# Gated state-space scan, then Hadamard-rotated ternary-weight gated feed-forward layer

A Trainium2 kernel in raw Bass, and a series of changes to it. Each change is traced through the code, then its result is given.

The kernel gives each engine its own hand-written instruction stream, and counting semaphores order the streams against each other. The outer loop runs k over `B + 1` = 5 passes of `STEPS` = 8 steps: batch k goes through the scan, batch k + 1 through its projections, and batch k - 1 through the feed-forward part. Each scan step handles two states: ScalarE makes `decay`, GpSimd makes `drive`, VectorE scans and multiplies by C, and TensorE transposes and sums the products in `PY`, with rings of four buffers between them. PSUM banks 0 to 3 serve the scan, while banks 4 to 7 are shared in turn by the projections, the one-time weight transposes and the feed-forward matmuls. Loads raise their semaphores by 16 each, and `Chain` objects make an engine wait on its own earlier instruction where the next one reads its result.

## The inputs

The reference program's inputs, by name, type and shape:

~~~text
x: float32 [4, 256, 256]
ctx_1024: float32 [4, 256, 128]
g_xattn: float32 [1]
g_ffn: float32 [1]
L0_xattn_in_proj_w: float32 [256, 128]
L0_xattn_conv_w: float32 [256, 4]
L0_xattn_conv_b: float32 [256]
L0_xattn_x_proj_w: float32 [40, 256]
L0_xattn_dt_proj_w: float32 [256, 8]
L0_xattn_dt_proj_b: float32 [256]
L0_xattn_A_log: float32 [256, 16]
L0_xattn_D: float32 [256]
L0_ffn_w_gate: float32 [1024, 256]
L0_ffn_w_up: float32 [1024, 256]
L0_ffn_w_down: float32 [256, 1024]
~~~

## The kernel

This version passes the check below. Parts that the changes do not touch are left out, as marked.

~~~python
import math
from contextlib import ExitStack
import concourse.bass as bass
from concourse import mybir
F32 = mybir.dt.float32
BF16 = mybir.dt.bfloat16
ALU = mybir.AluOpType
ACT = mybir.ActivationFunctionType
AX = mybir.AxisListType
P = 128
B, L, E = 4, 256, 256
DM, DS, DR, DC = 128, 16, 8, 4
I = 1024
HALF = E // P
LC = L // P
NI = I // P
NB = 2
STEPS = DS // NB
AHEAD = 3
RING = 4
LN_EPS = 1e-5
Q_EPS = 1e-5
QB = 128.0
MAGIC = 1.5 * 2.0 ** 23
DT0 = 96
class Chain:
    def __init__(self, sem, per_batch):
        self.sem, self.per_batch = sem, per_batch
    def begin(self, eng, batch):
        self.eng, self.base, self.count = eng, batch * self.per_batch, 0
        return self
    def __call__(self, ins):
        self.count += 1
        ins.then_inc(self.sem, 1)
        self.eng.wait_ge(self.sem, self.base + self.count)
    def end(self):
        assert self.count == self.per_batch, (self.count, self.per_batch)
def gated_ssm_ffn(nc, x, ctx_1024, g_xattn, g_ffn, in_proj_w, conv_w, conv_b, x_proj_w, dt_proj_w, dt_proj_b,
                  A_log, D, w_gate, w_up, w_down, ident, hadamard, out):
    stack = ExitStack()
    with stack:
        def sb(name, shape, dt=F32):
            return stack.enter_context(nc.sbuf_tensor(name, shape, dt))
        def sem(name):
            return stack.enter_context(nc.semaphore(name))
        xs = sb("xs", [P, B, LC, E])
        ctxs = sb("ctxs", [P, B, LC, DM])
        ctxT = sb("ctxT", [DM, B, L])
        id32 = sb("id32", [P, P])
        id16 = sb("id16", [P, P], BF16)
        had = sb("had", [P, P])
        sel = sb("sel", [3 * 2 * DS, 2 * DS], BF16)
        inw = sb("inw", [P, HALF, DM])
        inwT = sb("inwT", [DM, E])
        xpw = sb("xpw", [DT0 + DR, E])
        xpwT = sb("xpwT", [P, HALF, DT0 + DR])
        dtw = sb("dtw", [P, HALF, DT0 + DR])
        dtwT = sb("dtwT", [DT0 + DR, E])
        cw = sb("cw", [P, HALF, DC])
        cb = sb("cb", [P, HALF])
        dtb = sb("dtb", [P, HALF])
        dskip = sb("dskip", [P, HALF])
        alog = sb("alog", [P, HALF, DS])
        aneg = sb("aneg", [P, HALF, DS])
        gates = sb("gates", [P, 2])
        tg = sb("tg", [P, 2])
        onesf = sb("onesf", [P, P])
        eps_c = sb("eps_c", [P, 1])
        one_c = sb("one_c", [P, 1])
# ... lines 70 to 81 left out
        u = sb("u", [P, 2, HALF, L])
        bc3 = sb("bc3", [3 * 2 * DS, B, L], BF16)
        res1 = sb("res1", [3 * 2 * DS, L])
        mid = sb("mid", [3 * 2 * DS, L], BF16)
        dtlo = sb("dtlo", [DT0 + DR, L])
        spa = sb("spa", [P, HALF, L])
# ... lines 88 to 117 left out
        wT = sb("wT", [P, 3, 2 * I], BF16)
        hT = sb("hT", [P, LC, NI, P])
        wabs = hT[:].rearrange("p t a c -> p (t a c)")
        wsum = sb("wsum", [P, 3])
        wmean = sb("wmean", [P, 3])
        winv = sb("winv", [P, 3])
        wdeq = sb("wdeq", [P, 3])
        inter = wnat[:, 0].rearrange("p (t n) -> p t n", t=LC)
        hA = wnat[:, 1, 0:I]
        hB = wnat[:, 1, I:2 * I]
        hC = wnat[:, 2].rearrange("p (t n) -> p t n", t=LC)
        sg = wq[:, 0:2].rearrange("p m n -> p (m n)").bitcast(F32).rearrange("p (k n) -> p k n", k=4)
        am2 = sb("am2", [P, LC])
        inv2 = sb("inv2", [P, LC])
        sc2 = sb("sc2", [P, LC])
        dq2 = sb("dq2", [P, LC])
        tq = sb("tq", [P, I])
        q2 = wq[:, 2].rearrange("p (t n) -> p t n", t=LC)
        q2T = sb("q2T", [P, LC, NI, P], BF16)
        ot = sb("ot", [P, LC, E])
        bank = [stack.enter_context(nc.psum_tensor(f"bank{i}", [P, 512], F32)) for i in range(8)]
        PB, PC, PY = bank[0], (bank[1], bank[2]), bank[3]
        wgT = wT[:, 0].rearrange("p (h i) -> p h i", h=HALF)
        wuT = wT[:, 1].rearrange("p (h i) -> p h i", h=HALF)
        wdT = wT[:, 2].rearrange("p (a o) -> p a o", a=NI)
        ld_consts, ld_ctx0, ld_inw, ld_small, ld_ctx, ld_x, ld_id, ld_gate = (
            sem(n) for n in ("ld_consts", "ld_ctx0", "ld_inw", "ld_small", "ld_ctx", "ld_x", "ld_id", "ld_gate"))
        ld_conv, ld_w = sem("ld_conv"), [sem(f"ld_w{i}") for i in range(3)]
        zeroed, consts, decay_zeroed = sem("zeroed"), sem("consts"), sem("decay_zeroed")
        pe_setup, act_setup, dve_setup = sem("pe_setup"), sem("act_setup"), sem("dve_setup")
        act_gate, dve_aneg, dve_consts = sem("act_gate"), sem("dve_aneg"), sem("dve_consts")
        dve_stat1, act_r1, dve_r1 = sem("dve_stat1"), sem("act_r1"), sem("dve_r1")
        act_abs, pe_wsum, dve_winv, act_wt, dve_wq, pe_wT, dve_wT = (
            sem(n) for n in ("act_abs", "pe_wsum", "dve_winv", "act_wt", "dve_wq", "pe_wT", "dve_wT"))
        pe_B, act_B, act_decay, pool_drive, dve_scan, pe_C, dve_prod, pe_acc = (
            sem(n) for n in ("pe_B", "act_B", "act_decay", "pool_drive", "dve_scan", "pe_C", "dve_prod", "pe_acc"))
        pe_xin, act_tap, dve_conv, act_u, pe_xdbl, dve_split, act_dtlo, pe_draw = (
            sem(n) for n in ("pe_xin", "act_tap", "dve_conv", "act_u", "pe_xdbl", "dve_split", "act_dtlo", "pe_draw"))
        act_spread, act_sp, pool_delta, pool_du, dve_zn, act_sz, pe_szT, act_szT, pe_y, dve_x2 = (
            sem(n) for n in ("act_spread", "act_sp", "pool_delta", "pool_du", "dve_zn", "act_sz", "pe_szT", "act_szT",
                             "pe_y", "dve_x2"))
        dve_stat2, act_r2, dve_q, pe_qT, dve_qT, pe_gu, act_sg, dve_mul = (
            sem(n) for n in ("dve_stat2", "act_r2", "dve_q", "pe_qT", "dve_qT", "pe_gu", "act_sg", "dve_mul"))
        pool_h8, pe_tp, act_tp, pe_h, dve_sc, act_tq, dve_q2, pe_q2T, dve_q2T, pe_dn, dve_out = (
            sem(n) for n in ("pool_h8", "pe_tp", "act_tp", "pe_h", "dve_sc", "act_tq", "dve_q2", "pe_q2T", "dve_q2T",
                             "pe_dn", "dve_out"))
        stored = [sem(f"stored_{t}") for t in range(LC)]
        pool_front_link = Chain(sem("pool_front_link"), 3)
        pool_fold = sem("pool_fold")
        dve_tok = sem("dve_tok")
        dve_once = sem("dve_once")
        act_r2_link = Chain(sem("act_r2_link"), 1)
        act_sp_link = Chain(sem("act_sp_link"), 1)
        dve_conv_link = Chain(sem("dve_conv_link"), 4)
        dve_split_link = Chain(sem("dve_split_link"), 3)
        dve_x2_link = Chain(sem("dve_x2_link"), 1)
        dve_stat_link = Chain(sem("dve_stat_link"), 1)
        dve_ln_link = Chain(sem("dve_ln_link"), 10)
        dve_sc_link = Chain(sem("dve_sc_link"), 3)
        block = stack.enter_context(nc.Block())
        @block.sync
        def _(sp):
            rows = x_rows(x)
            cr = x_rows(ctx_1024)
            sp.dma_start(ctxs[:, 0], cr[0]).then_inc(ld_ctx0, 16)
            sp.dma_start(inw[:], in_proj_w.rearrange("(h p) d -> p h d", p=P)).then_inc(ld_inw, 16)
            for i in range(3):
                sp.dma_start(xpw[2 * DS * i:2 * DS * (i + 1), :], x_proj_w[DR:DR + 2 * DS, :]).then_inc(ld_small, 16)
            sp.dma_start(xpw[DT0:DT0 + DR, :], x_proj_w[0:DR, :]).then_inc(ld_small, 16)
            sp.wait_ge(zeroed, 1)
            sp.dma_start(dtw[:, :, DT0:DT0 + DR], dt_proj_w.rearrange("(h p) r -> p h r", p=P)).then_inc(ld_small, 16)
            for b in range(B):
                sp.dma_start(xs[:, b], rows[b]).then_inc(ld_x, 16)
            for b in range(1, B):
                sp.dma_start(ctxs[:, b], cr[b]).then_inc(ld_ctx, 16)
            sp.dma_start(had[:], hadamard).then_inc(ld_id, 16)
            for b in range(B):
                for t in range(LC):
                    sp.wait_ge(dve_out, LC * b + t + 1)
                    sp.dma_start(x_rows(out)[b][:, t], ot[:, t]).then_inc(stored[t], 16)
            for t in range(LC):
                sp.wait_ge(stored[t], 16 * B)
        @block.tensor
        def _(pe):
            def setup():
                pe.wait_ge(ld_consts, 16)
                pe.wait_ge(ld_ctx0, 16)
                for c in range(LC):
                    last = nc.tensor.transpose(bank[4][:, P * c:P * (c + 1)], ctxs[:, 0, c], id32[:])
                last.then_inc(pe_setup, 1)
                pe.wait_ge(ld_inw, 16)
                for h in range(HALF):
                    last = nc.tensor.transpose(bank[5][:, P * h:P * (h + 1)], inw[:, h], id32[:])
                last.then_inc(pe_setup, 1)
                pe.wait_ge(ld_small, 16 * 5)
                for h in range(HALF):
                    last = nc.tensor.transpose(bank[6][:, P * h:P * h + DT0 + DR], xpw[:, P * h:P * (h + 1)],
                                               id32[0:DT0 + DR, 0:DT0 + DR])
                last.then_inc(pe_setup, 1)
                for h in range(HALF):
                    last = nc.tensor.transpose(bank[7][0:DT0 + DR, P * h:P * (h + 1)], dtw[:, h], id32[:])
                last.then_inc(pe_setup, 1)
            def setup_late():
                pe.wait_ge(ld_ctx, 16 * (B - 1))
                for b in range(1, B):
                    for c in range(LC):
                        at = (b - 1) * L + P * c
                        last = nc.tensor.transpose(bank[1 + at // 512][:, at % 512:at % 512 + P], ctxs[:, b, c], id32[:])
                last.then_inc(pe_setup, 1)
            def B_rows(m):
                b, j = divmod(m, STEPS)
                pe.wait_ge(dve_split, b + 1)
                if m >= 1:
                    pe.wait_ge(act_B, m)
                for n in range(NB):
                    last = nc.tensor.matmul(PB[:, L * n:L * (n + 1)], row_pick(NB * j + n), bc3[:, b, :],
                                            start=True, stop=True)
                last.then_inc(pe_B, 1)
            def C_rows(m):
                b, j = divmod(m, STEPS)
                pe.wait_ge(dve_split, b + 1)
                if m >= 2:
                    pe.wait_ge(dve_prod, m - 1)
                if m < 2:
                    pe.wait_ge(act_setup, 5)
                for n in range(NB):
                    last = nc.tensor.matmul(PC[m % 2][:, L * n:L * (n + 1)], row_pick(DS + NB * j + n), bc3[:, b, :],
                                            start=True, stop=True)
                last.then_inc(pe_C, 1)
            def row_pick(r):
                return sel[:, r:r + 1].to_broadcast([3 * 2 * DS, P])
            def accumulate(g):
                b, j = divmod(g, STEPS)
                pe.wait_ge(dve_prod, g + 1)
                if j == 0 and b >= 1:
                    pe.wait_ge(dve_x2, b)
                for h in range(HALF):
                    for n in range(NB):
                        for c in range(LC):
                            last = nc.tensor.matmul(PY[:, E * c + P * h:E * c + P * (h + 1)],
                                                    prod[:, g % RING, h, n, P * c:P * (c + 1)], id32[:],
                                                    is_transpose=True, start=(j == 0 and h == n == c == 0), stop=False,
                                                    skip_group_check=True)
                last.then_inc(pe_acc, 1)
                if j == STEPS - 1:
                    pe.wait_ge(pool_du, b + 1)
                    for h in range(HALF):
                        for c in range(LC):
                            last = nc.tensor.matmul(PY[:, E * c + P * h:E * c + P * (h + 1)],
                                                    skip[:, b % 2, h, P * c:P * (c + 1)], id32[:],
                                                    is_transpose=True, start=False, stop=(h == HALF - 1 and c == LC - 1),
                                                    skip_group_check=True)
                    last.then_inc(pe_y, 1)
            def in_proj(n):
                if n == 0:
                    pe.wait_ge(act_setup, 4)
                elif n == 1:
                    pe.wait_ge(act_setup, 5)
                if n == 2:
                    pe.wait_ge(dve_wT, 6)
                if n >= 3:
                    pe.wait_ge(act_tq, LC * (n - 2))
                for h in range(HALF):
                    last = nc.tensor.matmul(bank[4][:, L * h:L * (h + 1)], inwT[:, P * h:P * (h + 1)], ctxT[:, n, :],
                                            start=True, stop=True)
                last.then_inc(pe_xin, 1)
            def x_dbl(n, f):
                pe.wait_ge(act_u, n + 1)
                if f >= 0:
                    pe.wait_ge(dve_mul, 4 * f + 4)
                for h in range(HALF):
                    last = nc.tensor.matmul(bank[4][0:DT0 + DR, 0:L], xpwT[:, h, :], u[:, n % 2, h, :],
                                            start=(h == 0), stop=(h == HALF - 1))
                last.then_inc(pe_xdbl, 1)
            def dt_proj(n, f):
                pe.wait_ge(act_dtlo, n + 1)
                if f >= 0:
                    pe.wait_ge(act_tp, LC * f + 1)
                for h in range(HALF):
                    last = nc.tensor.matmul(bank[5][:, L * h:L * (h + 1)], dtwT[DT0:DT0 + DR, P * h:P * (h + 1)],
                                            dtlo[DT0:DT0 + DR, :], start=True, stop=True)
                last.then_inc(pe_draw, 1)
            def gate_T(n, f):
                pe.wait_ge(act_sz, n + 1)
                if f >= 0:
                    pe.wait_ge(act_tp, LC * f + 2)
                for h in range(HALF):
                    for c in range(LC):
                        last = nc.tensor.transpose(bank[6][:, E * c + P * h:E * c + P * (h + 1)],
                                                   sz[:, h, P * c:P * (c + 1)], id32[:])
                last.then_inc(pe_szT, 1)
            def tokens_T(f):
                pe.wait_ge(dve_q, f + 1)
                if f >= 1:
                    pe.wait_ge(dve_q2T, LC * f)
                for c in range(LC):
                    for h in range(HALF):
                        last = nc.tensor.transpose(bank[7].bitcast(BF16)[:, L * h + P * c:L * h + P * (c + 1)],
                                                   q[:, c, P * h:P * (h + 1)], id16[:])
                last.then_inc(pe_qT, 1)
            def gate_up(f, n):
                pe.wait_ge(dve_qT, f + 1)
                if f == 0:
                    pe.wait_ge(dve_wT, 6)
                for t in range(LC):
                    for i in range(2):
# ... lines 324 to 328 left out
                        if k == 1 and n >= B:
                            pe.wait_ge(act_tq, LC * f)
                        if k >= 2:
                            pe.wait_ge(dve_mul, 4 * f + k - 1)
# ... lines 333 to 337 left out
            def inter_T(f, t, n):
                pe.wait_ge(pool_h8, LC * f + t + 1)
                if t == 0:
                    pe.wait_ge(dve_mul, 4 * f + 3)
                else:
                    if n < B:
                        pe.wait_ge(act_spread, n + 1)
                    pe.wait_ge(act_tp, LC * f + 1)
                for a in range(NI):
                    last = nc.tensor.transpose(bank[5 + a // 4][:, P * (a % 4):P * (a % 4 + 1)],
                                               hC[:, t, P * a:P * (a + 1)], id32[:])
                last.then_inc(pe_tp, 1)
            def hadamard_mm(f, t, n):
# ... lines 351 to 357 left out
                else:
                    pe.wait_ge(dve_q2T, LC * f + 1)
                    pe.wait_ge(act_tq, LC * f + 1)
                for a in range(NI):
                    last = nc.tensor.matmul(bank[7 if a < 4 else 4][:, P * (a % 4):P * (a % 4 + 1)],
                                            hT[:, t, a, :], had[:], start=True, stop=True)
                last.then_inc(pe_h, 1)
            def q2_T(f, t):
                pe.wait_ge(dve_q2, LC * f + t + 1)
                for a in range(NI):
                    last = nc.tensor.transpose(bank[7].bitcast(BF16)[:, P * a:P * (a + 1)],
                                               q2[:, t, P * a:P * (a + 1)], id16[:])
                last.then_inc(pe_q2T, 1)
            def down(f, t, n):
                pe.wait_ge(dve_q2T, LC * f + t + 1)
                if t == 0:
                    pe.wait_ge(act_tp, LC * f + 2)
                elif n < B:
                    pe.wait_ge(act_szT, n + 1)
                for a in range(NI):
                    last = nc.tensor.matmul(bank[5 + t][:, 0:E], q2T[:, t, a, :], wdT[:, a, :],
                                            start=(a == 0), stop=(a == NI - 1))
                last.then_inc(pe_dn, 1)
            def weight_sum():
                pe.wait_ge(act_abs, 3)
                nc.tensor.matmul(bank[7][:, 0:3], onesf[:], wsum[:], start=True, stop=True).then_inc(pe_wsum, 1)
            def weight_T(i):
                m, part = divmod(i, 2)
                pe.wait_ge(dve_wq, m + 1)
                if i >= 3:
                    pe.wait_ge(dve_wT, i - 2)
                bk = bank[(7, 4, 5)[i % 3]].bitcast(BF16)
                for k in range(8):
                    if m < 2:
                        blk = wq[:, m].rearrange("p (a h c) -> p h a c", a=NI, h=HALF)[:, part, k, :]
                    else:
                        a, oh = 4 * part + k // 2, k % 2
                        blk = wq[:, m].rearrange("p (o a c) -> p o a c", o=HALF, a=NI)[:, oh, a, :]
                    last = nc.tensor.transpose(bk[:, P * k:P * (k + 1)], blk, id16[:])
                last.then_inc(pe_wT, 1)
            setup()
            in_proj(0)
            setup_late()
            pe.wait_ge(dve_consts, 1)
            x_dbl(0, -1)
            dt_proj(0, -1)
            B_rows(0)
            C_rows(0)
            for m in range(1, AHEAD):
                B_rows(m)
            gate_T(0, -1)
            for k in range(B + 1):
                f, n = k - 1, k + 1
                for s in range(STEPS):
                    g = STEPS * k + s
                    if k < B:
                        if g + AHEAD < B * STEPS:
                            B_rows(g + AHEAD)
                        if g + 1 < B * STEPS:
                            C_rows(g + 1)
                    if s == 0 and n < B:
                        in_proj(n)
                    if f >= 0:
                        if s == 0:
                            tokens_T(f)
                        if s == 1:
                            gate_up(f, n)
                    if s == 2 and n < B:
                        x_dbl(n, f)
                    if f >= 0 and s == 2:
                        inter_T(f, 0, n)
                    if s == 3 and n < B:
                        dt_proj(n, f)
                    if f >= 0:
                        if s == 3:
                            hadamard_mm(f, 0, n)
                        if s == 4:
                            inter_T(f, 1, n)
                            q2_T(f, 0)
                        if s == 5:
                            hadamard_mm(f, 1, n)
                            down(f, 0, n)
                    if s == 5 and n < B:
                        gate_T(n, f)
                    if f >= 0:
                        if s == 6:
                            q2_T(f, 1)
                        if s == 7:
                            down(f, 1, n)
                    if k == 0:
                        if s == 3:
                            weight_sum()
                        if s >= 4:
                            for i in ((0,), (1, 2), (3, 4), (5,))[s - 4]:
                                weight_T(i)
                    if k < B:
                        accumulate(g)
        @block.scalar
        def _(act):
            def setup_loads():
                act.dma_start(id32[:], ident).then_inc(ld_consts, 16)
                act.dma_start(cw[:], conv_w.rearrange("(h p) k -> p h k", p=P)).then_inc(ld_conv, 16)
                for dst, src in ((cb, conv_b), (dtb, dt_proj_b), (dskip, D)):
                    with nc.allow_non_contiguous_dma(reason="one value per partition"):
                        act.dma_start(dst[:], src.rearrange("(h p) -> p h", p=P)).then_inc(ld_conv, 16)
                act.dma_start(alog[:], A_log.rearrange("(h p) n -> p h n", p=P)).then_inc(ld_gate, 16)
                act.dma_start(gates[:, 0:1], g_xattn.partition_broadcast(P)).then_inc(ld_gate, 16)
                act.dma_start(gates[:, 1:2], g_ffn.partition_broadcast(P)).then_inc(ld_gate, 16)
                act.dma_start(wnat[:, 0].rearrange("p (a h) -> p a h", a=NI),
                              w_gate.rearrange("(a p) h -> p a h", p=P)).then_inc(ld_w[0], 16)
                act.dma_start(wnat[:, 1].rearrange("p (a h) -> p a h", a=NI),
                              w_up.rearrange("(a p) h -> p a h", p=P)).then_inc(ld_w[1], 16)
                act.dma_start(wnat[:, 2].rearrange("p (o i) -> p o i", o=HALF),
                              w_down.rearrange("(o p) i -> p o i", p=P)).then_inc(ld_w[2], 16)
            def copy_B(m):
                act.wait_ge(pe_B, m + 1)
                if m >= RING:
                    act.wait_ge(pool_drive, m - RING + 1)
                nc.scalar.copy(Bs[:, m % RING], PB[:].rearrange("p (n l) -> p n l", n=NB)).then_inc(act_B, 1)
            def decays(m):
                b, j = divmod(m, STEPS)
                act.wait_ge(pool_delta, b + 1)
                if m >= RING:
                    act.wait_ge(dve_scan, m - RING + 1)
                for h in range(HALF):
                    for n in range(NB):
                        last = nc.scalar.activation(decay[:, m % RING, h, n, 1:L], delta[:, b % 2, h, 1:L], ACT.Exp,
                                                    bias=zero_c[:], scale=aneg[:, h, NB * j + n:NB * j + n + 1])
                last.then_inc(act_decay, 1)
            def first_tap(n):
                act.wait_ge(pe_xin, n + 1)
                for h in range(HALF):
                    last = nc.scalar.activation(conv[:, h, :], bank[4][:, L * h:L * (h + 1)], ACT.Identity,
                                                bias=cb[:, h:h + 1], scale=cw[:, h, DC - 1:DC])
                last.then_inc(act_tap, 1)
            def silu_u(n):
                act.wait_ge(dve_conv, n + 1)
                nc.scalar.activation(u[:, n % 2], conv[:], ACT.Silu, bias=zero_c[:]).then_inc(act_u, 1)
            def silu_z(n):
                act.wait_ge(dve_zn, n + 1)
                if n >= 1:
                    act.wait_ge(pe_szT, n)
                nc.scalar.activation(sz[:], zn[:], ACT.Silu, bias=zero_c[:]).then_inc(act_sz, 1)
            def dt_rows(n):
                act.wait_ge(pe_xdbl, n + 1)
                nc.scalar.copy(dtlo[DT0:DT0 + DR, :], bank[4][DT0:DT0 + DR, 0:L]).then_inc(act_dtlo, 1)
# ... lines 504 to 517 left out
            def gate_out(n):
                act.wait_ge(pe_szT, n + 1)
                if n >= 2:
                    act.wait_ge(dve_x2, n - 1)
                nc.scalar.activation(szT[:, n % 2], bank[6][:].rearrange("p (c e) -> p c e", c=LC), ACT.Copy,
                                     scale=tg[:, 0:1]).then_inc(act_szT, 1)
            def rstd2(f):
                link = act_r2_link.begin(act, f)
                act.wait_ge(dve_stat2, f + 1)
                link(nc.scalar.activation(ln2[:], mv2[:, :, 1], ACT.Ln, bias=eps_c[:]))
                nc.scalar.activation(r2[:], ln2[:], ACT.Exp, bias=zero_c[:], scale=-0.5).then_inc(act_r2, 1)
                link.end()
            def silu_gate(f):
                for k in range(4):
                    act.wait_ge(pe_gu, 4 * f + k + 1)
                    nc.scalar.activation(sg[:, k, :], bank[5 if k % 2 == 0 else 7][:], ACT.Silu, bias=zero_c[:],
                                         scale=gs[:, k // 2:k // 2 + 1]).then_inc(act_sg, 1)
            def inter_out(f, t):
                act.wait_ge(pe_tp, LC * f + t + 1)
                for i in range(2):
                    last = nc.scalar.copy(hT[:, t, 4 * i:4 * (i + 1)], bank[5 + i][:].rearrange("p (a c) -> p a c", a=4))
                last.then_inc(act_tp, 1)
            def quant_down(f, t):
                act.wait_ge(dve_sc, LC * f + t + 1)
                if LC * f + t >= 1:
                    act.wait_ge(dve_q2, LC * f + t)
                for i in range(2):
                    last = nc.scalar.activation(tq[:, 512 * i:512 * (i + 1)], bank[7 if i == 0 else 4][:], ACT.Identity,
                                                bias=magic_c[:], scale=sc2[:, t:t + 1])
                last.then_inc(act_tq, 1)
            def weight_abs(m):
                act.wait_ge(ld_w[m], 16)
                if m >= 1:
                    act.wait_ge(act_abs, m)
                nc.scalar.activation(wabs, wnat[:, m], ACT.Abs, bias=zero_c[:],
                                     accum_out=wsum[:, m:m + 1]).then_inc(act_abs, 1)
            def weight_scale(m):
                act.wait_ge(dve_winv, 1)
                act.wait_ge(act_abs, 3)
                nc.scalar.activation(wnat[:, m], wnat[:, m], ACT.Identity, bias=magic_c[:],
                                     scale=winv[:, m:m + 1]).then_inc(act_wt, 1)
# ... lines 559 to 561 left out
            nc.scalar.activation(tg[:], gates[:], ACT.Tanh, bias=zero_c[:])
            nc.scalar.activation(aneg[:], alog[:], ACT.Exp, bias=zero_c[:]).then_inc(act_gate, 1)
            act.wait_ge(pe_setup, 1)
            nc.scalar.copy(ctxT[:, 0], bank[4][:, 0:L]).then_inc(act_setup, 1)
# ... lines 566 to 584 left out
            softplus(0)
            act.wait_ge(dve_aneg, 1)
            act.wait_ge(decay_zeroed, 1)
            for m in range(AHEAD):
# ... lines 589 to 633 left out
            def drives(m):
                b, j = divmod(m, STEPS)
                pool.wait_ge(act_B, m + 1)
                pool.wait_ge(pool_du, b + 1)
                if m >= RING:
                    pool.wait_ge(dve_scan, m - RING + 1)
                for h in range(HALF):
                    last = nc.gpsimd.tensor_tensor(
                        drive[:, m % RING, h], du[:, b % 2, h, :].unsqueeze(1).to_broadcast([P, NB, L]),
                        Bs[:, m % RING], ALU.mult)
                last.then_inc(pool_drive, 1)
# ... lines 645 to 698 left out
        def _(dve):
            once = [0]
            def link_once(ins):
                once[0] += 1
                ins.then_inc(dve_once, 1)
                dve.wait_ge(dve_once, once[0])
            def newton(link, r, v, mv, tmp):
                link(nc.vector.tensor_scalar(v, mv, LN_EPS, None, ALU.add))
                link(nc.vector.tensor_tensor(tmp, r, r, ALU.mult))
                link(nc.vector.tensor_tensor(tmp, tmp, v, ALU.mult))
                link(nc.vector.tensor_scalar(tmp, tmp, -0.5, 1.5, ALU.mult, ALU.add))
                return nc.vector.tensor_tensor(r, r, tmp, ALU.mult)
            def scan(g):
                dve.wait_ge(act_decay, g + 1)
                dve.wait_ge(pool_drive, g + 1)
                nc.vector.tensor_tensor_scan(
                    state[:, g % 2].rearrange("p h n l -> p (h n l)"), decay[:, g % RING].rearrange("p h n l -> p (h n l)"),
                    drive[:, g % RING].rearrange("p h n l -> p (h n l)"), 0.0, ALU.mult, ALU.add).then_inc(dve_scan, 1)
            def times_C(g):
                dve.wait_ge(dve_scan, g + 1)
                dve.wait_ge(pe_C, g + 1)
                if g >= RING:
                    dve.wait_ge(pe_acc, g - RING + 1)
                nc.vector.tensor_tensor(
                    prod[:, g % RING].rearrange("p h n l -> p h (n l)"),
                    state[:, g % 2].rearrange("p h n l -> p h (n l)"),
                    PC[g % 2][:].unsqueeze(1).to_broadcast([P, HALF, NB * L]), ALU.mult).then_inc(dve_prod, 1)
# ... lines 726 to 737 left out
            def norm_z(n):
                dve.wait_ge(dve_r1, 1)
                if n >= 1:
                    dve.wait_ge(act_sz, n)
                for h in range(HALF):
                    i = HALF * n + h
                    last = nc.vector.tensor_scalar(zn[:, h], xs[:, n, h], mv1[:, i, 0:1], r1[:, i:i + 1],
                                                   ALU.subtract, ALU.mult)
                last.then_inc(dve_zn, 1)
            def split(n):
                link = dve_split_link.begin(dve, n)
                k = 2 * DS
                dve.wait_ge(pe_xdbl, n + 1)
                src = bank[4][0:3 * k, 0:L]
# ... lines 752 to 758 left out
            def residual(f):
                link = dve_x2_link.begin(dve, f)
                dve.wait_ge(pe_y, f + 1)
                dve.wait_ge(act_szT, f + 1)
                nc.vector.tensor_tensor(yg[:], PY[:].rearrange("p (c e) -> p c e", c=LC), szT[:, f % 2],
                                        ALU.mult).then_inc(dve_x2, 1)
                dve.wait_ge(dve_x2, f + 1)
                link(nc.vector.tensor_tensor(x2[:, f % 2], yg[:], xs[:, f], ALU.add))
                link.end()
            def stats2(f):
                link = dve_stat_link.begin(dve, f)
                for c in range(LC):
                    ins = nc.vector.bn_stats(st2[:, c], x2[:, f % 2, c])
                link(ins)
                for c in range(LC):
                    ins = nc.vector.bn_aggr(mv2[:, c], st2[:, c])
                ins.then_inc(dve_stat2, 1)
                link.end()
# ... lines 777 to 796 left out
            def tokens_out(f):
                dve.wait_ge(pe_qT, f + 1)
                nc.vector.tensor_scalar(qT[:], bank[7].bitcast(BF16)[:, 0:HALF * L].rearrange("p (h l) -> p h l", h=HALF),
                                        -QB, None, ALU.max).then_inc(dve_qT, 1)
            def gate_times_up(f):
                for k in range(4):
                    t, i = divmod(k, 2)
                    dve.wait_ge(act_sg, 4 * f + k + 1)
                    dve.wait_ge(pe_gu, 4 * f + k + 1)
                    nc.vector.scalar_tensor_tensor(
                        out=inter[:, t, 512 * i:512 * (i + 1)], in0=bank[6 if i == 0 else 4][:], scalar=us[:, t:t + 1],
                        in1=sg[:, k, :], op0=ALU.mult, op1=ALU.mult).then_inc(dve_mul, 1)
            def absmax2(f, t):
                link = dve_sc_link.begin(dve, LC * f + t)
                dve.wait_ge(pe_h, LC * f + t + 1)
                nc.vector.tensor_reduce(am2[:, t:t + 1], bank[7][:], AX.X, ALU.max, apply_absolute_value=True)
                link(nc.vector.tensor_reduce(inv2[:, t:t + 1], bank[4][:], AX.X, ALU.max, apply_absolute_value=True))
                link(nc.vector.tensor_scalar(am2[:, t:t + 1], am2[:, t:t + 1], inv2[:, t:t + 1], Q_EPS, ALU.max, ALU.max))
                link(nc.vector.reciprocal(inv2[:, t:t + 1], am2[:, t:t + 1]))
                nc.vector.tensor_scalar(dq2[:, t:t + 1], am2[:, t:t + 1], wdeq[:, 2:3], None, ALU.mult)
                nc.vector.tensor_scalar(sc2[:, t:t + 1], inv2[:, t:t + 1], QB, None, ALU.mult).then_inc(dve_sc, 1)
                link.end()
            def round_down(f, t):
                dve.wait_ge(act_tq, LC * f + t + 1)
                nc.vector.tensor_scalar(q2[:, t], tq[:], MAGIC + QB - 1, MAGIC, ALU.min, ALU.subtract).then_inc(dve_q2, 1)
            def q2_out(f, t):
                dve.wait_ge(pe_q2T, LC * f + t + 1)
                nc.vector.tensor_scalar(q2T[:, t], bank[7].bitcast(BF16)[:].rearrange("p (a c) -> p a c", a=NI),
                                        -QB, None, ALU.max).then_inc(dve_q2T, 1)
            def result(f, t):
                dve.wait_ge(pe_dn, LC * f + t + 1)
                if f >= 1:
                    dve.wait_ge(stored[t], 16 * f)
                nc.vector.scalar_tensor_tensor(out=ot[:, t], in0=bank[5 + t][:, 0:E], scalar=dq2[:, t:t + 1],
                                               in1=x2[:, f % 2, t], op0=ALU.mult, op1=ALU.add).then_inc(dve_out, 1)
            def weight_means():
                dve.wait_ge(pe_wsum, 1)
                link_once(nc.vector.tensor_scalar(wmean[:], bank[7][:, 0:3], 1.0 / (2 * P * I), Q_EPS, ALU.mult, ALU.max))
                link_once(nc.vector.tensor_scalar(wdeq[:, 0:2], wmean[:, 0:2], 1.0 / QB, None, ALU.mult))
                link_once(nc.vector.tensor_scalar(wdeq[:, 2:3], wmean[:, 2:3], tg[:, 1:2], 1.0 / QB, ALU.mult, ALU.mult))
                nc.vector.reciprocal(winv[:], wmean[:]).then_inc(dve_winv, 1)
            def weight_round(m):
                dve.wait_ge(act_wt, m + 1)
                nc.vector.tensor_scalar(wq[:, m], wnat[:, m], MAGIC + 1.0, MAGIC, ALU.min, ALU.subtract).then_inc(dve_wq, 1)
            def weight_out(i):
                dve.wait_ge(pe_wT, i + 1)
                nc.vector.tensor_scalar(wT[:].rearrange("p m n -> p (m n)")[:, I * i:I * (i + 1)],
                                        bank[(7, 4, 5)[i % 3]].bitcast(BF16)[:], -1.0, None, ALU.max).then_inc(dve_wT, 1)
            dve.wait_ge(ld_consts, 16)
            nc.vector.tensor_copy(id16[:], id32[:])
            for i in range(3):
                k = slice(2 * DS * i, 2 * DS * (i + 1))
                last = nc.vector.tensor_copy(sel[k, :], id32[k, k])
            last.then_inc(dve_consts, 1)
            dve.wait_ge(act_gate, 1)
            nc.vector.tensor_scalar(aneg[:], aneg[:], -1.0, None, ALU.mult).then_inc(dve_aneg, 1)
            dve.wait_ge(ld_x, 16 * B)
            for i in range(B * LC):
                last = nc.vector.bn_stats(st1[:, i], xs[:, i // LC, i % LC])
            link_once(last)
            for i in range(B * LC):
                last = nc.vector.bn_aggr(mv1[:, i], st1[:, i])
            last.then_inc(dve_stat1, 1)
            dve.wait_ge(ld_conv, 16 * 4)
            conv_taps(0)
            dve.wait_ge(act_r1, 2)
            dve.wait_ge(dve_stat1, 1)
            newton(link_once, r1[:], ve1[:], mv1[:, :, 1], nt1[:]).then_inc(dve_r1, 1)
            norm_z(0)
            split(0)
            for k in range(B + 1):
                f, n = k - 1, k + 1
                for s in range(STEPS):
                    g = STEPS * k + s
                    if k < B:
                        scan(g)
                    if f >= 0:
                        if s == 0:
                            residual(f)
                        if s == 1:
                            tokens_out(f)
                        if s == 5:
                            q2_out(f, 0)
                        if s == 7:
# ... lines 881 to 892 left out
                        gate_times_up(f)
                    if s == 2 and n < B:
                        split(n)
                    if f >= 0:
                        if s == 3:
                            absmax2(f, 0)
                        if s == 4:
                            round_down(f, 0)
                        if s == 5:
                            absmax2(f, 1)
                        if s == 6:
                            result(f, 0)
                            round_down(f, 1)
                        if s == 7:
                            result(f, 1)
                    if k == 0:
                        if s == 3:
                            weight_means()
                        if s >= 4:
                            for m in ((0,), (1,), (2,), ())[s - 4]:
                                weight_round(m)
                            for i in ((), (0, 1), (2, 3), (4, 5))[s - 4]:
                                weight_out(i)
def x_rows(t):
    return t.rearrange("b (h p) n -> b p h n", p=P)
_INS = ['x', 'ctx_1024', 'g_xattn', 'g_ffn', 'L0_xattn_in_proj_w', 'L0_xattn_conv_w', 'L0_xattn_conv_b',
        'L0_xattn_x_proj_w', 'L0_xattn_dt_proj_w', 'L0_xattn_dt_proj_b', 'L0_xattn_A_log', 'L0_xattn_D',
        'L0_ffn_w_gate', 'L0_ffn_w_up', 'L0_ffn_w_down']
def _constants():
    import numpy as np
    h = np.ones((1, 1), np.float32)
    while h.shape[0] < P:
        h = np.block([[h, h], [h, -h]])
    return {"ident": np.eye(P, dtype=np.float32), "hadamard": (h / math.sqrt(I)).astype(np.float32)}
def kernel(**inputs):
    import numpy as np
    import concourse.bacc as bacc
    from concourse.bass_utils import run_bass_kernel_spmd
    nc = bacc.Bacc("TRN2", target_bir_lowering=False, num_devices=1)
    arrays, args = {}, []
    for name, a in [(n, np.ascontiguousarray(inputs[n])) for n in _INS] + list(_constants().items()):
        arrays[f"in_{name}_dram"] = a
        args.append(nc.dram_tensor(f"in_{name}_dram", a.shape, mybir.dt.from_np(a.dtype), kind="ExternalInput").ap())
    out = nc.dram_tensor("out_0_dram", (B, L, E), F32, kind="ExternalOutput").ap()
    gated_ssm_ffn(nc, *args, out)
    return run_bass_kernel_spmd(nc, [arrays], core_ids=[0]).results[0]["out_0_dram"]
~~~

## The check

Each version is built for the chip and then run in the instruction-level simulator with its race detector on. The run must end, and the outputs must be finite and agree with the reference within bounds. A version can fail by a data race (a PSUM bank conflict among them), a semaphore race, a deadlock, NaN or inf, wrong values, a read of memory that it has not written, or a refusal by the build. The simulator fills memory that was never written with NaN and refuses most reads of bytes that still belong to an earlier tile.

## Change 1, to the kernel above

~~~diff
--- before.py
+++ after.py
@@ -36,7 +36,7 @@
     def end(self):
         assert self.count == self.per_batch, (self.count, self.per_batch)
 def gated_ssm_ffn(nc, x, ctx_1024, g_xattn, g_ffn, in_proj_w, conv_w, conv_b, x_proj_w, dt_proj_w, dt_proj_b,
-                  A_log, D, w_gate, w_up, w_down, ident, hadamard, out):
+                  A_log, D, w_gate, w_up, w_down, ident, identb, hadamard, pick, out):
     stack = ExitStack()
     with stack:
         def sb(name, shape, dt=F32):
@@ -145,7 +145,7 @@
         ld_conv, ld_w = sem("ld_conv"), [sem(f"ld_w{i}") for i in range(3)]
         zeroed, consts, decay_zeroed = sem("zeroed"), sem("consts"), sem("decay_zeroed")
         pe_setup, act_setup, dve_setup = sem("pe_setup"), sem("act_setup"), sem("dve_setup")
-        act_gate, dve_aneg, dve_consts = sem("act_gate"), sem("dve_aneg"), sem("dve_consts")
+        act_gate, dve_aneg = sem("act_gate"), sem("dve_aneg")
         dve_stat1, act_r1, dve_r1 = sem("dve_stat1"), sem("act_r1"), sem("dve_r1")
         act_abs, pe_wsum, dve_winv, act_wt, dve_wq, pe_wT, dve_wT = (
             sem(n) for n in ("act_abs", "pe_wsum", "dve_winv", "act_wt", "dve_wq", "pe_wT", "dve_wT"))
@@ -200,7 +200,7 @@
         @block.tensor
         def _(pe):
             def setup():
-                pe.wait_ge(ld_consts, 16)
+                pe.wait_ge(ld_consts, 16 * 3)
                 pe.wait_ge(ld_ctx0, 16)
                 for c in range(LC):
                     last = nc.tensor.transpose(bank[4][:, P * c:P * (c + 1)], ctxs[:, 0, c], id32[:])
@@ -398,7 +398,6 @@
             setup()
             in_proj(0)
             setup_late()
-            pe.wait_ge(dve_consts, 1)
             x_dbl(0, -1)
             dt_proj(0, -1)
             B_rows(0)
@@ -456,6 +455,8 @@
         def _(act):
             def setup_loads():
                 act.dma_start(id32[:], ident).then_inc(ld_consts, 16)
+                act.dma_start(id16[:], identb).then_inc(ld_consts, 16)
+                act.dma_start(sel[:], pick).then_inc(ld_consts, 16)
                 act.dma_start(cw[:], conv_w.rearrange("(h p) k -> p h k", p=P)).then_inc(ld_conv, 16)
                 for dst, src in ((cb, conv_b), (dtb, dt_proj_b), (dskip, D)):
                     with nc.allow_non_contiguous_dma(reason="one value per partition"):
@@ -842,12 +843,6 @@
                 dve.wait_ge(pe_wT, i + 1)
                 nc.vector.tensor_scalar(wT[:].rearrange("p m n -> p (m n)")[:, I * i:I * (i + 1)],
                                         bank[(7, 4, 5)[i % 3]].bitcast(BF16)[:], -1.0, None, ALU.max).then_inc(dve_wT, 1)
-            dve.wait_ge(ld_consts, 16)
-            nc.vector.tensor_copy(id16[:], id32[:])
-            for i in range(3):
-                k = slice(2 * DS * i, 2 * DS * (i + 1))
-                last = nc.vector.tensor_copy(sel[k, :], id32[k, k])
-            last.then_inc(dve_consts, 1)
             dve.wait_ge(act_gate, 1)
             nc.vector.tensor_scalar(aneg[:], aneg[:], -1.0, None, ALU.mult).then_inc(dve_aneg, 1)
             dve.wait_ge(ld_x, 16 * B)
@@ -920,10 +915,13 @@
         'L0_ffn_w_gate', 'L0_ffn_w_up', 'L0_ffn_w_down']
 def _constants():
     import numpy as np
+    import ml_dtypes
     h = np.ones((1, 1), np.float32)
     while h.shape[0] < P:
         h = np.block([[h, h], [h, -h]])
-    return {"ident": np.eye(P, dtype=np.float32), "hadamard": (h / math.sqrt(I)).astype(np.float32)}
+    return {"ident": np.eye(P, dtype=np.float32), "identb": np.eye(P, dtype=ml_dtypes.bfloat16),
+            "hadamard": (h / math.sqrt(I)).astype(np.float32),
+            "pick": np.tile(np.eye(2 * DS, dtype=ml_dtypes.bfloat16), (3, 1))}
 def kernel(**inputs):
     import numpy as np
     import concourse.bacc as bacc
~~~

The change loads `id16` and `sel` from the host constants `identb` and `pick` instead of copying them from `id32` on VectorE, and replaces the `dve_consts` wait with a higher count on `ld_consts`. Two things are to be checked: whether `ld_consts` at 48 orders all three loads before every TensorE read, and whether `pick` and the argument order reproduce the old contents of `sel` and `id16`.

`setup_loads` issues three DMAs that raise `ld_consts`, into `id32`, `id16` and `sel`, each with `.then_inc(ld_consts, 16)`. The total is 3 × 16 = 48, and no load can add more than its own 16, so the count reaches 48 only when all three have given their full increment, in whatever order they finish. `pe.wait_ge(ld_consts, 16 * 3)` is the first line of `setup`, and `setup()` is the first call in TensorE's program. Every transpose with `id32` or `id16` and every `row_pick` on `sel` stands behind it.

`sel` is [96, 32] in BF16. The old loop copied three diagonal 32 × 32 blocks `id32[k, k]`, so it held three stacked identities, and `np.tile(np.eye(2 * DS, ...), (3, 1))` builds the same 96 × 32 array. `identb` is the 128 × 128 identity; ones and zeros are exact in bfloat16, and source and destination dtypes agree. After the 15 names of `_INS`, `_constants` yields `ident`, `identb`, `hadamard`, `pick`, which is the order in the signature before `out`. Both tensors hold their old contents.

Verdict: it passes the check.

Result: the version passed the check.

## Change 2, on top of change 1

~~~diff
--- before.py
+++ after.py
@@ -200,7 +200,7 @@
         @block.tensor
         def _(pe):
             def setup():
-                pe.wait_ge(ld_consts, 16 * 3)
+                pe.wait_ge(ld_consts, 16)
                 pe.wait_ge(ld_ctx0, 16)
                 for c in range(LC):
                     last = nc.tensor.transpose(bank[4][:, P * c:P * (c + 1)], ctxs[:, 0, c], id32[:])
~~~

The change lowers TensorE's first wait on `ld_consts` from 48 to 16, while three DMAs still increment that semaphore. Two things are to be checked: whether `ld_consts` at 16 guarantees that all of `id32` has landed before the first transpose in `setup`, and whether another wait orders the loads of `sel` and `id16` before `B_rows`, `C_rows`, `weight_T` and `tokens_T` read them.

Three DMAs in `setup_loads`, into `id32`, `id16` and `sel`, are issued one after another with no wait between them, and each adds 16 to `ld_consts`. The Trainium skill, "DMA: Bandwidth & Descriptors", states that up to 16 DMA engines finish independently, each adding one for its own share, and that loads in flight on one semaphore can fill each other's count. These loads span 128, 128 and 96 partitions, so each uses 16 engines. Ten shares of `id32`, four of `id16` and two of `sel` already make 16, with six shares of `id32` missing.

`pe.wait_ge(ld_consts, 16)` therefore does not name one load: the first can meet it, and so can the later ones. The next wait, on `ld_ctx0`, concerns `ctxs`. The first transpose then reads all of `id32[:]`, which is a semaphore race.

`B_rows`, `C_rows`, `weight_T` and `tokens_T` wait for counts that ScalarE and VectorE instructions raise, such as `dve_split` and `dve_wq`, not for `ld_consts`. `setup()` runs before all of them.

Verdict: it fails with a semaphore race.

Result: the version failed with a semaphore race.

~~~text
SemaphoreRace: PE (I-89) waits for semaphore $100 ld_consts >= 16, which can be met by Activation (I-1231) (incremented it to 16) and also by Activation (I-1233) (incremented it to 48): on hardware the wait may pass after either.
~~~

## Change 3, on top of change 1

~~~diff
--- before.py
+++ after.py
@@ -273,10 +273,8 @@
                     pe.wait_ge(act_setup, 4)
                 elif n == 1:
                     pe.wait_ge(act_setup, 5)
-                if n == 2:
-                    pe.wait_ge(dve_wT, 6)
                 if n >= 3:
-                    pe.wait_ge(act_tq, LC * (n - 2))
+                    pe.wait_ge(act_tq, LC * (n - 3) + 2)
                 for h in range(HALF):
                     last = nc.tensor.matmul(bank[4][:, L * h:L * (h + 1)], inwT[:, P * h:P * (h + 1)], ctxT[:, n, :],
                                             start=True, stop=True)
~~~

The change drops the wait on `dve_wT` before `in_proj(2)` and rewrites the `act_tq` count that `in_proj` waits for from `n` of 3 on. Two things are to be checked: whether an earlier TensorE wait orders `in_proj(2)`'s write of `bank[4]` after `weight_out(4)` reads it, and whether the rewritten `act_tq` count still covers `quant_down`'s last read of `bank[4]`.

`weight_T(i)` writes `bank[(7, 4, 5)[i % 3]]`, so i of 4 uses `bank[4]`. `weight_out(4)` reads that bank in VectorE's step k = 0, s = 7 and raises `dve_wT` to 5. TensorE calls `in_proj(2)` at k = 1, s = 0, and for n of 2 it now waits for nothing. The highest `dve_wT` count waited for before it is 3, in `weight_T(5)`, which covers `weight_out(2)`. `accumulate(7)` waits for `dve_prod` of 8, from `times_C(7)`. That call needs `scan(7)` and must precede `residual(0)`, which waits for `pe_y`; between those two the loop body has room for it only above `weight_out`. `B_rows(11)` and `C_rows(9)` add `act_B` of 11, `dve_split` of 2 and the same `dve_prod`.

So the matmul into `bank[4]` can start while `weight_out(4)` still reads it. The Trainium skill, "PSUM — Partial Sum Buffer", states that two engines in one bank and quadrant collide without arbitration. This is a data race.

With `LC` of 2, `LC * (n - 3) + 2` equals `LC * (n - 2)`, so the `act_tq` count is unchanged.

Verdict: it fails with a data race.

Result: the version failed with a data race.

~~~text
PsumBankConflict: PSUM bank conflict (core 0): PE WRITE(bank4) and the earlier DVE READ(bank4) both use PSUM bank 4, partitions 0-31, and nothing orders them: the earlier instruction is DVE instruction #76 and engine PE is only synchronized with DVE instructions through #75. Two engines may not access one 2048-byte PSUM bank within the same 32-partition quadrant at the same time, reads included and whether or not their bytes overlap (here partitions 0-127 on DVE and 0-127 on PE): the bank is one single-ported RAM per partition and the hardware does not arbitrate. On trn2 the NEFF runs to completion and NRT reports TRAINIUM_NC_ERROR_TYPE_PSUM_COLLISION (NRT_EXEC_COMPLETED_WITH_ERR, code 1004), a colliding read can return corrupted data and a colliding Activation or DVE write is mostly dropped; measured for every pairing of a PE write, an Activation read or write and a DVE read or write in one block, clean across quadrants and across banks. Order the two with a semaphore wait, or put them on different banks. (neuron-cc's scheduler fences such pairs, in a pass concourse does not run; Tile serializes the accesses to each PSUM bank.)
[cut]
~~~

## Change 4, to the kernel above

~~~diff
--- before.py
+++ after.py
@@ -398,7 +398,6 @@
             setup()
             in_proj(0)
             setup_late()
-            pe.wait_ge(dve_consts, 1)
             x_dbl(0, -1)
             dt_proj(0, -1)
             B_rows(0)
~~~

The change removes TensorE's only wait on `dve_consts`, which stood before `x_dbl(0, -1)`, and leaves VectorE's copies into `id16` and `sel` in place. Two things are to be checked: whether the `dve_split` wait in `B_rows(0)` and `C_rows(0)` orders the `sel` copies before `row_pick` is read, and whether the `dve_wq` wait in `weight_T` orders the `id16` copy before its first read.

`x_dbl(0, -1)` reads `xpwT` and `u`, and `dt_proj(0, -1)` reads `dtwT` and `dtlo`. `sel` is first read through `row_pick` in `B_rows(0)`, behind `pe.wait_ge(dve_split, b + 1)`, a count of 1; `C_rows(0)` has the same wait. VectorE's program opens with the `id16` copy and the three `sel` copies. `split(0)` is its last call before the step loop, after the scaling of `aneg`, eight `bn_stats` and eight `bn_aggr`. The Trainium skill, "VectorE: DVE Perf Modes", states that an op right behind another can read stale what that one wrote, and that a semaphore or one op in between removes this. VectorE takes its queue in order, and `link_once(last)` behind the last `bn_stats` makes it wait on an instruction issued after the copies. The copies are therefore in place when `split(0)` runs.

`id16` is read by `weight_T`, `tokens_T` and `q2_T`. `weight_T(0)` comes first, at k = 0, s = 4, since the other two need f of 0 or more. It waits for `dve_wq` of 1, raised by `weight_round(0)`, which VectorE issues inside the step loop, behind `split(0)`. `id32` keeps its own wait of 16 on a semaphore with a single load, so every read stays ordered.

Verdict: it passes the check.

Result: the version passed the check.
